# Tensor-engine warm-up matmuls on a zeroed buffer at the start of the window-block kernel

A Trainium2 kernel in raw Bass, reviewed for correctness before it was run.

## The reference

~~~python
import numpy as np
import jax
import jax.numpy as jnp
def _softmax(x, axis=-1):
    return jax.nn.softmax(x, axis=axis)
def _gelu(x):
    return jax.nn.gelu(x, approximate=True)
def _silu(x):
    return jax.nn.silu(x)
def _sigmoid(x):
    return jax.nn.sigmoid(x)
def _layernorm(x, axis=-1, eps=1e-05):
    m = jnp.mean(x, axis=axis, keepdims=True)
    v = jnp.var(x, axis=axis, keepdims=True)
    return (x - m) / jnp.sqrt(v + eps)
def _scatter_add(tgt, idx, src, axis=0):
    return tgt.at[idx].add(src)
def _segment_sum(src, seg, n):
    return jax.ops.segment_sum(src, seg, n)
kernel_name = 'mk_conv_seq_d1_conv_nchw256_r4_8e952e'
def setup_inputs(seed: int=0):
    np.random.seed(seed)
    _w = jnp.asarray
    def _rec_inputs():
        import jax
        import jax.numpy as jnp
        _gk = jax.random.key(seed)
        x = -0.000125 + 0.9999 * jax.random.normal(jax.random.fold_in(_gk, 1), (32, 64, 16, 16), jnp.float32)
        return x
    x = _rec_inputs()
    def _L0_conv_setup():
        import jax, jax.numpy as jnp
        from jax import lax
        import numpy as np
        WR = 7
        NH = 4
        FF = 3.0
        def _conv_bn(x, w, s, b, groups=1):
            y = lax.conv_general_dilated(x, w, (1, 1), 'SAME', dimension_numbers=('NCHW', 'OIHW', 'NCHW'), feature_group_count=groups)
            return y * s[None, :, None, None] + b[None, :, None, None]
        def _ffn(x, w1, s1, b1, w2, s2, b2):
            return _conv_bn(jax.nn.relu(_conv_bn(x, w1, s1, b1)), w2, s2, b2)
        def _focus(t):
            n0 = jnp.linalg.norm(t, axis=-1, keepdims=True)
            tp = t ** FF
            return tp / jnp.linalg.norm(tp, axis=-1, keepdims=True) * n0
        def _attn(xw, wq, wkv, pos, scale_p, dwc_w, dwc_b, proj_w, proj_b):
            Bw, N, C = xw.shape
            hd = C // NH
            q = xw @ wq.T
            kv = xw @ wkv.T
            k, v = (kv[..., :C], kv[..., C:])
            k = k + pos
            sc = jax.nn.softplus(scale_p)
            q = (jax.nn.relu(q) + 1e-06) / sc
            k = (jax.nn.relu(k) + 1e-06) / sc
            q, k = (_focus(q), _focus(k))
            heads = lambda t: t.reshape(Bw, N, NH, hd).transpose(0, 2, 1, 3).reshape(Bw * NH, N, hd)
            q, k, v = (heads(q), heads(k), heads(v))
            z = 1.0 / (jnp.einsum('bic,bc->bi', q, k.sum(axis=1)) + 1e-06)
            if N * N * (hd + hd) > hd * hd * (N + N):
                kv2 = jnp.einsum('bjc,bjd->bcd', k, v)
                y = jnp.einsum('bic,bcd,bi->bid', q, kv2, z)
            else:
                qk = jnp.einsum('bic,bjc->bij', q, k)
                y = jnp.einsum('bij,bjd,bi->bid', qk, v, z)
            num = int(round(N ** 0.5))
            fm = v.reshape(-1, num, num, hd).transpose(0, 3, 1, 2)
            fm = lax.conv_general_dilated(fm, dwc_w, (1, 1), 'SAME', dimension_numbers=('NCHW', 'OIHW', 'NCHW'), feature_group_count=hd)
            fm = fm + dwc_b[None, :, None, None]
            y = y + fm.transpose(0, 2, 3, 1).reshape(-1, N, hd)
            y = y.reshape(Bw, NH, N, hd).transpose(0, 2, 1, 3).reshape(Bw, N, C)
            return y @ proj_w.T + proj_b
        def _windowed_attn(x, wq, wkv, pos, scale_p, dwc_w, dwc_b, proj_w, proj_b):
            B, C, H, W = x.shape
            xh = x.transpose(0, 2, 3, 1)
            pb, pr = (-H % WR, -W % WR)
            xh = jnp.pad(xh, ((0, 0), (0, pb), (0, pr), (0, 0)))
            pH, pW = (H + pb, W + pr)
            nH, nW = (pH // WR, pW // WR)
            xw = xh.reshape(B, nH, WR, nW, WR, C).transpose(0, 1, 3, 2, 4, 5)
            xw = xw.reshape(B * nH * nW, WR * WR, C)
            xw = _attn(xw, wq, wkv, pos, scale_p, dwc_w, dwc_b, proj_w, proj_b)
            xh = xw.reshape(B, nH, nW, WR, WR, C).transpose(0, 1, 3, 2, 4, 5).reshape(B, pH, pW, C)
            return xh[:, :H, :W].transpose(0, 3, 1, 2)
        def _forward(x, dw0_w, dw0_s, dw0_b, f0_w1, f0_s1, f0_b1, f0_w2, f0_s2, f0_b2, wq, wkv, pos, scale_p, dwc_w, dwc_b, proj_w, proj_b, dw1_w, dw1_s, dw1_b, f1_w1, f1_s1, f1_b1, f1_w2, f1_s2, f1_b2):
            C = x.shape[1]
            x = x + _conv_bn(x, dw0_w, dw0_s, dw0_b, groups=C)
            x = x + _ffn(x, f0_w1, f0_s1, f0_b1, f0_w2, f0_s2, f0_b2)
            x = x + _windowed_attn(x, wq, wkv, pos, scale_p, dwc_w, dwc_b, proj_w, proj_b)
            x = x + _conv_bn(x, dw1_w, dw1_s, dw1_b, groups=C)
            x = x + _ffn(x, f1_w1, f1_s1, f1_b1, f1_w2, f1_s2, f1_b2)
            return x
        key = jax.random.key(seed)
        ks = iter(jax.random.split(key, 32))
        rn = lambda shape, s=0.02: jax.random.normal(next(ks), shape, jnp.float32) * s
        C, H, B = (64, 16, 32)
        hid, hd = (2 * C, C // NH)
        d = {'x': jax.random.normal(next(ks), (B, C, H, H), jnp.float32)}
        d.update(dw0_w=rn((C, 1, 3, 3)), dw0_s=jnp.ones(C), dw0_b=jnp.zeros(C))
        d.update(f0_w1=rn((hid, C, 1, 1)), f0_s1=jnp.ones(hid), f0_b1=jnp.zeros(hid), f0_w2=rn((C, hid, 1, 1)), f0_s2=jnp.ones(C), f0_b2=jnp.zeros(C))
        d.update(wq=rn((C, C)), wkv=rn((2 * C, C)), pos=rn((1, WR * WR, C)), scale_p=rn((1, 1, C)), dwc_w=rn((hd, 1, 5, 5)), dwc_b=jnp.zeros(hd), proj_w=rn((C, C)), proj_b=jnp.zeros(C))
        d.update(dw1_w=rn((C, 1, 3, 3)), dw1_s=jnp.ones(C), dw1_b=jnp.zeros(C))
        d.update(f1_w1=rn((hid, C, 1, 1)), f1_s1=jnp.ones(hid), f1_b1=jnp.zeros(hid), f1_w2=rn((C, hid, 1, 1)), f1_s2=jnp.ones(C), f1_b2=jnp.zeros(C))
        return d
    _L0_conv_all = _L0_conv_setup()
    _L0_conv_in = {k: v for k, v in _L0_conv_all.items() if k in ('dw0_w', 'dw0_s', 'dw0_b', 'f0_w1', 'f0_s1', 'f0_b1', 'f0_w2', 'f0_s2', 'f0_b2', 'wq', 'wkv', 'pos', 'scale_p', 'dwc_w', 'dwc_b', 'proj_w', 'proj_b', 'dw1_w', 'dw1_s', 'dw1_b', 'f1_w1', 'f1_s1', 'f1_b1', 'f1_w2', 'f1_s2', 'f1_b2')}
    del _L0_conv_all
    return {'x': x, 'L0_conv_dw0_w': _L0_conv_in['dw0_w'], 'L0_conv_dw0_s': _L0_conv_in['dw0_s'], 'L0_conv_dw0_b': _L0_conv_in['dw0_b'], 'L0_conv_f0_w1': _L0_conv_in['f0_w1'], 'L0_conv_f0_s1': _L0_conv_in['f0_s1'], 'L0_conv_f0_b1': _L0_conv_in['f0_b1'], 'L0_conv_f0_w2': _L0_conv_in['f0_w2'], 'L0_conv_f0_s2': _L0_conv_in['f0_s2'], 'L0_conv_f0_b2': _L0_conv_in['f0_b2'], 'L0_conv_wq': _L0_conv_in['wq'], 'L0_conv_wkv': _L0_conv_in['wkv'], 'L0_conv_pos': _L0_conv_in['pos'], 'L0_conv_scale_p': _L0_conv_in['scale_p'], 'L0_conv_dwc_w': _L0_conv_in['dwc_w'], 'L0_conv_dwc_b': _L0_conv_in['dwc_b'], 'L0_conv_proj_w': _L0_conv_in['proj_w'], 'L0_conv_proj_b': _L0_conv_in['proj_b'], 'L0_conv_dw1_w': _L0_conv_in['dw1_w'], 'L0_conv_dw1_s': _L0_conv_in['dw1_s'], 'L0_conv_dw1_b': _L0_conv_in['dw1_b'], 'L0_conv_f1_w1': _L0_conv_in['f1_w1'], 'L0_conv_f1_s1': _L0_conv_in['f1_s1'], 'L0_conv_f1_b1': _L0_conv_in['f1_b1'], 'L0_conv_f1_w2': _L0_conv_in['f1_w2'], 'L0_conv_f1_s2': _L0_conv_in['f1_s2'], 'L0_conv_f1_b2': _L0_conv_in['f1_b2']}
def reference(x, L0_conv_dw0_w, L0_conv_dw0_s, L0_conv_dw0_b, L0_conv_f0_w1, L0_conv_f0_s1, L0_conv_f0_b1, L0_conv_f0_w2, L0_conv_f0_s2, L0_conv_f0_b2, L0_conv_wq, L0_conv_wkv, L0_conv_pos, L0_conv_scale_p, L0_conv_dwc_w, L0_conv_dwc_b, L0_conv_proj_w, L0_conv_proj_b, L0_conv_dw1_w, L0_conv_dw1_s, L0_conv_dw1_b, L0_conv_f1_w1, L0_conv_f1_s1, L0_conv_f1_b1, L0_conv_f1_w2, L0_conv_f1_s2, L0_conv_f1_b2):
    import jax
    import jax.numpy as jnp
    def _L0_conv_ref(x, dw0_w, dw0_s, dw0_b, f0_w1, f0_s1, f0_b1, f0_w2, f0_s2, f0_b2, wq, wkv, pos, scale_p, dwc_w, dwc_b, proj_w, proj_b, dw1_w, dw1_s, dw1_b, f1_w1, f1_s1, f1_b1, f1_w2, f1_s2, f1_b2):
        import jax, jax.numpy as jnp
        from jax import lax
        import numpy as np
        WR = 7
        NH = 4
        FF = 3.0
        def _conv_bn(x, w, s, b, groups=1):
            y = lax.conv_general_dilated(x, w, (1, 1), 'SAME', dimension_numbers=('NCHW', 'OIHW', 'NCHW'), feature_group_count=groups)
            return y * s[None, :, None, None] + b[None, :, None, None]
        def _ffn(x, w1, s1, b1, w2, s2, b2):
            return _conv_bn(jax.nn.relu(_conv_bn(x, w1, s1, b1)), w2, s2, b2)
        def _focus(t):
            n0 = jnp.linalg.norm(t, axis=-1, keepdims=True)
            tp = t ** FF
            return tp / jnp.linalg.norm(tp, axis=-1, keepdims=True) * n0
        def _attn(xw, wq, wkv, pos, scale_p, dwc_w, dwc_b, proj_w, proj_b):
            Bw, N, C = xw.shape
            hd = C // NH
            q = xw @ wq.T
            kv = xw @ wkv.T
            k, v = (kv[..., :C], kv[..., C:])
            k = k + pos
            sc = jax.nn.softplus(scale_p)
            q = (jax.nn.relu(q) + 1e-06) / sc
            k = (jax.nn.relu(k) + 1e-06) / sc
            q, k = (_focus(q), _focus(k))
            heads = lambda t: t.reshape(Bw, N, NH, hd).transpose(0, 2, 1, 3).reshape(Bw * NH, N, hd)
            q, k, v = (heads(q), heads(k), heads(v))
            z = 1.0 / (jnp.einsum('bic,bc->bi', q, k.sum(axis=1)) + 1e-06)
            if N * N * (hd + hd) > hd * hd * (N + N):
                kv2 = jnp.einsum('bjc,bjd->bcd', k, v)
                y = jnp.einsum('bic,bcd,bi->bid', q, kv2, z)
            else:
                qk = jnp.einsum('bic,bjc->bij', q, k)
                y = jnp.einsum('bij,bjd,bi->bid', qk, v, z)
            num = int(round(N ** 0.5))
            fm = v.reshape(-1, num, num, hd).transpose(0, 3, 1, 2)
            fm = lax.conv_general_dilated(fm, dwc_w, (1, 1), 'SAME', dimension_numbers=('NCHW', 'OIHW', 'NCHW'), feature_group_count=hd)
            fm = fm + dwc_b[None, :, None, None]
            y = y + fm.transpose(0, 2, 3, 1).reshape(-1, N, hd)
            y = y.reshape(Bw, NH, N, hd).transpose(0, 2, 1, 3).reshape(Bw, N, C)
            return y @ proj_w.T + proj_b
        def _windowed_attn(x, wq, wkv, pos, scale_p, dwc_w, dwc_b, proj_w, proj_b):
            B, C, H, W = x.shape
            xh = x.transpose(0, 2, 3, 1)
            pb, pr = (-H % WR, -W % WR)
            xh = jnp.pad(xh, ((0, 0), (0, pb), (0, pr), (0, 0)))
            pH, pW = (H + pb, W + pr)
            nH, nW = (pH // WR, pW // WR)
            xw = xh.reshape(B, nH, WR, nW, WR, C).transpose(0, 1, 3, 2, 4, 5)
            xw = xw.reshape(B * nH * nW, WR * WR, C)
            xw = _attn(xw, wq, wkv, pos, scale_p, dwc_w, dwc_b, proj_w, proj_b)
            xh = xw.reshape(B, nH, nW, WR, WR, C).transpose(0, 1, 3, 2, 4, 5).reshape(B, pH, pW, C)
            return xh[:, :H, :W].transpose(0, 3, 1, 2)
        def _forward(x, dw0_w, dw0_s, dw0_b, f0_w1, f0_s1, f0_b1, f0_w2, f0_s2, f0_b2, wq, wkv, pos, scale_p, dwc_w, dwc_b, proj_w, proj_b, dw1_w, dw1_s, dw1_b, f1_w1, f1_s1, f1_b1, f1_w2, f1_s2, f1_b2):
            C = x.shape[1]
            x = x + _conv_bn(x, dw0_w, dw0_s, dw0_b, groups=C)
            x = x + _ffn(x, f0_w1, f0_s1, f0_b1, f0_w2, f0_s2, f0_b2)
            x = x + _windowed_attn(x, wq, wkv, pos, scale_p, dwc_w, dwc_b, proj_w, proj_b)
            x = x + _conv_bn(x, dw1_w, dw1_s, dw1_b, groups=C)
            x = x + _ffn(x, f1_w1, f1_s1, f1_b1, f1_w2, f1_s2, f1_b2)
            return x
        return _forward(x, dw0_w, dw0_s, dw0_b, f0_w1, f0_s1, f0_b1, f0_w2, f0_s2, f0_b2, wq, wkv, pos, scale_p, dwc_w, dwc_b, proj_w, proj_b, dw1_w, dw1_s, dw1_b, f1_w1, f1_s1, f1_b1, f1_w2, f1_s2, f1_b2)
    def _gn(v, G=32, eps=1e-05):
        B_, C_, H_, W_ = v.shape
        g = v.reshape(B_, G, C_ // G, H_, W_)
        m = jnp.mean(g, axis=(2, 3, 4), keepdims=True)
        s = jnp.var(g, axis=(2, 3, 4), keepdims=True)
        return ((g - m) / jnp.sqrt(s + eps)).reshape(v.shape)
    def _ln_c(v, eps=1e-06):
        m = jnp.mean(v, axis=1, keepdims=True)
        s = jnp.var(v, axis=1, keepdims=True)
        return (v - m) / jnp.sqrt(s + eps)
    def _ln_t(v, eps=1e-05):
        m = jnp.mean(v, axis=-1, keepdims=True)
        s = jnp.var(v, axis=-1, keepdims=True)
        return (v - m) / jnp.sqrt(s + eps)
    def _to_tokens(v):
        B_, C_, H_, W_ = v.shape
        return v.reshape(B_, C_, H_ * W_).transpose(0, 2, 1)
    def _from_tokens(t, like):
        B_, C_, H_, W_ = like.shape
        return t.transpose(0, 2, 1).reshape(B_, C_, H_, W_)
    x = _L0_conv_ref(x, L0_conv_dw0_w, L0_conv_dw0_s, L0_conv_dw0_b, L0_conv_f0_w1, L0_conv_f0_s1, L0_conv_f0_b1, L0_conv_f0_w2, L0_conv_f0_s2, L0_conv_f0_b2, L0_conv_wq, L0_conv_wkv, L0_conv_pos, L0_conv_scale_p, L0_conv_dwc_w, L0_conv_dwc_b, L0_conv_proj_w, L0_conv_proj_b, L0_conv_dw1_w, L0_conv_dw1_s, L0_conv_dw1_b, L0_conv_f1_w1, L0_conv_f1_s1, L0_conv_f1_b1, L0_conv_f1_w2, L0_conv_f1_s2, L0_conv_f1_b2)
    return x
_drawn_inputs = setup_inputs
def setup_inputs(seed=0):
    import zlib
    import numpy as np
    out = dict(_drawn_inputs(seed))
    spreads = {'L0_conv_dw0_s': (1.0, 0.6),
     'L0_conv_dw0_b': (0.0, 0.1),
     'L0_conv_f0_s1': (1.0, 0.6),
     'L0_conv_f0_b1': (0.0, 0.457),
     'L0_conv_f0_s2': (1.0, 0.6),
     'L0_conv_f0_b2': (0.0, 0.1),
     'L0_conv_dwc_b': (0.0, 0.535),
     'L0_conv_proj_b': (0.0, 0.1),
     'L0_conv_dw1_s': (1.0, 0.6),
     'L0_conv_dw1_b': (0.0, 0.1),
     'L0_conv_f1_s1': (1.0, 0.6),
     'L0_conv_f1_b1': (0.0, 0.531),
     'L0_conv_f1_s2': (1.0, 0.6),
     'L0_conv_f1_b2': (0.0, 0.1)}
    factors = {'L0_conv_wq': 8.0,
     'L0_conv_wkv': 6.137,
     'L0_conv_pos': 8.0,
     'L0_conv_scale_p': 8.0,
     'L0_conv_dwc_w': 8.0,
     'L0_conv_proj_w': 3.438}
    for name, (base, spread) in spreads.items():
        noise = np.random.default_rng([zlib.crc32(name.encode()), seed]).standard_normal(out[name].shape)
        drawn = base * np.exp(spread * noise) if base else spread * noise
        out[name] = jnp.asarray(drawn.astype(out[name].dtype))
    for name, factor in factors.items():
        out[name] = (out[name] * factor).astype(out[name].dtype)
    return out
~~~

## The kernel before

This version passed the check below.

Parts that the change does not touch are left out, as marked.

~~~python
from contextlib import ExitStack
import numpy as np
import concourse.bass as bass
from concourse import mybir
F32 = mybir.dt.float32
ALU = mybir.AluOpType
ACT = mybir.ActivationFunctionType
AX_X = mybir.AxisListType.X
B, C, HW, HID = 32, 64, 16, 128
NH, HD, WR = 4, 16, 7
PX = HW * HW
NG = 8
GP = 2
GC = GP * PX
NB = 4
KVB = 4
DX = [0, -1, 1]
VC = C + NH
XW = 8 * VC
RW = 10 * VC
EPS = 1e-6
WIN = 4 * WR * WR
CONSTS = [("ident", 128), ("sel", 196), ("mask0", 1), ("mask5", 5), ("mask3", 3), ("head_mask", NH), ("pad_sum", 5)]
TAPS = [("dwk_0", 192), ("dwk_1", 192), ("eye", 32), ("dws_0", 2), ("dws_1", 2)]
WEIGHTS = [("dwb_0", 1), ("dwb_1", 1), ("fb1_0", 1), ("fb1_1", 1), ("fb2_0", 1), ("fb2_1", 1), ("dwcb", 1), ("projb", 1),
# ... lines 26 to 28 left out
TABLES = [("tfull", HD * 64), ("trest", HD * 32)]
# ... lines 30 to 35 left out
CCOL, CTOT = columns(CONSTS)
ACOL, ATOT = columns(TAPS)
WCOL, WTOT = columns(WEIGHTS)
TCOL, TTOT = columns(TABLES)
# ... lines 40 to 92 left out
class Count:
    def __init__(self, sem):
        self.sem, self.n = sem, 0
    def mark(self, ins):
        ins.then_inc(self.sem, 1)
        self.n += 1
        return self.n
def window_block_kernel(nc, x, taps_in, weights, consts, tables, out):
    SLOTS = 2 * NG + 1
    QUADRANTS = [(0, 0), (1, 1), (0, 1), (1, 0)]
    mid = nc.dram_tensor("mid", [B, C, HW, HW], F32).ap()
# ... lines 104 to 107 left out
    with ExitStack() as ctx:
        def sb(name, *shape):
            return ctx.enter_context(nc.sbuf_tensor(name, list(shape), F32))
        def sem(name):
            return ctx.enter_context(nc.semaphore(name))
        ps = ctx.enter_context(nc.psum_tensor("ps", [128, 8 * 512], F32))
        def bank(k, n=1):
            return ps[:, 512 * k:512 * (k + n)]
        P_H, P_A, P_B = 2, 4, 6
# ... lines 117 to 134 left out
        dwf = sb("dwf", 96, 2, 2, 3, 32)
        x1 = sb("x1", 128, 2, GC)
        hid = sb("hid", 128, 2, 2, GC)
        x2 = sb("x2", 128, NG, GP, WIN + 64)
        w1s = sb("w1s", 128, 2, 128)
        w2s = sb("w2s", 128, 2, C)
        bsum = sb("bsum", 128, 2)
        sp = sb("sp", 128, 8, C)
        ewide = sb("ewide", 128, 10 * C)
        pose = sb("pose", 128, 2, C)
        kpad = sb("kpad", 49, 6, C)
        kpn = sb("kpn", 49, 4)
        padm = sb("padm", 128, 5, NH)
        projc = sb("projc", 128, 1)
        kraw = sb("kraw", 128, 2, 5, C)
        t1 = sb("t1", 128, 2, 2, 5, C)
        sq = sb("sq", 128, 2, 2, 5, C)
        t3 = sb("t3", 128, 2, 2, 2, 5, C)
        s6 = sb("s6", 128, 2, 2, 5, C)
        nrm = sb("nrm", 128, 4, 10)
        rat = sb("rat", 128, 2, 20)
        foc = sb("foc", 128, NG, 2, 10)
        geps = sb("geps", 128, NG, 10)
        kf = sb("kf", 128, 2, 5, C)
        vfull = sb("vfull", 128, NG, 8, VC)
        vrest = sb("vrest", 128, NG, 2, C)
        vm = sb("vm", 128, 2, 2, 5, VC)
        kvm = sb("kvm", 128, KVB, XW + RW + VC)
        qt = sb("qt", 128, KVB, GC + 8)
        yr = sb("yr", 128, 2, VC)
        den = sb("den", 128, 2, 2, 5, NH)
        y = sb("y", 128, 2, 10, C)
        fm = sb("fm", 128, 2, NG, 4, C)
        fmr = sb("fmr", 128, NG, 2, C)
        yt = sb("yt", 128, 2, GC)
        xw = sb("xw", 128, GP, PX)
        x3 = sb("x3", 128, 2, GC)
        a_in, w_in, c_in, t_in = sem("a_in"), sem("w_in"), sem("c_in"), sem("t_in")
        xc_in = [sem(f"xc_in{b}") for b in range(NB)]
        zeroed, taps_ready, scaled, set_up = sem("zeroed"), sem("taps_ready"), sem("scaled"), sem("set_up")
        abs_ready, exp_ready, u_ready, ln_ready = sem("abs_ready"), sem("exp_ready"), sem("u_ready"), sem("ln_ready")
        pad_ratio, pad_root, pads_focused, setup_ps, ones_set = (sem("pad_ratio"), sem("pad_root"), sem("pads_focused"),
                                                                 sem("setup_ps"), sem("ones_set"))
        conv_ps, x1_ready, h_ps, h_ready, f_ps, x2_ready = (sem("conv_ps"), sem("x1_ready"), sem("h_ps"), sem("h_ready"),
                                                            sem("f_ps"), sem("x2_ready"))
        qkv_ps, kraw_ready, k_ready, q_ready, v_ready, vm_ready = (sem("qkv_ps"), sem("kraw_ready"), sem("k_ready"),
                                                                   sem("q_ready"), sem("v_ready"), sem("vm_ready"))
        sq_ready, t3k_ready, t3q_ready, s6_ready, n2_ready = (sem("sq_ready"), sem("t3k_ready"), sem("t3q_ready"),
                                                              sem("s6_ready"), sem("n2_ready"))
        ratio_ready, foc_ready, kf_ready, geps_ready = sem("ratio_ready"), sem("foc_ready"), sem("kf_ready"), sem("geps_ready")
        kvx_ps, kvr_ps, kvx_ready, kvr_ready, pads_added = (sem("kvx_ps"), sem("kvr_ps"), sem("kvx_ready"),
                                                            sem("kvr_ready"), sem("pads_added"))
        qt_ps, qt_ready, z_ps, y_ready, ysum_ready = (sem("qt_ps"), sem("qt_ready"), sem("z_ps"), sem("y_ready"),
                                                      sem("ysum_ready"))
        fm_ps, fm_ready, yt_ps, yt_ready, pj_ps, x3_ready = (sem("fm_ps"), sem("fm_ready"), sem("yt_ps"), sem("yt_ready"),
                                                             sem("pj_ps"), sem("x3_ready"))
        xw_ready, mid_out, stored = sem("xw_ready"), sem("mid_out"), sem("stored")
        kfull_ready, vrest_ready = sem("kfull_ready"), sem("vrest_ready")
        dve_step = sem("dve_step")
        FM_CHUNKS = [(0, 0, 6, 7), (0, 2, None, None), (0, 1, 6, 7), (1, 0, 2, 3), (1, 1, 7, 1), (1, 2, 7, None)]
        def spare(n):
            return nextconv(n) % 2
        def place(wy, wx):
            return WR * WR * (2 * wx + wy)
        def natural(t, j):
            return t[:, PX * j:PX * j + PX].rearrange("p (h w) -> p h w", w=HW)
        def squares_of(t, j):
            return natural(t, j)[:, 0:14, 0:14].rearrange("p h (x w) -> p x h w", w=WR)
        def right_of(t):
            return t[:, 0:GC].rearrange("p (j h w) -> p j h w", j=GP, w=HW)[:, :, :, 14:16]
        def bottom_of(t, n):
            return t[:, 0:GC].rearrange("p (j h w) -> p j h w", j=GP, w=HW)[:, :, 14:16, 0:n].rearrange("p j h w -> p j w h")
        block = ctx.enter_context(nc.Block())
        @block.sync
        def _(eng):
            def rows(src, m):
                b, g = m % NB, m % NG
                dst = xc[:, b].rearrange("p k n -> p k n")
                for dy in (1, 0, 2):
                    to = slice(max(0, 1 - dy) * HW, PX - max(0, dy - 1) * HW)
                    of = slice(max(0, dy - 1) * HW, PX - max(0, 1 - dy) * HW)
                    eng.dma_start(dst[32 * dy:32 * dy + 32, :, to], by_row(src)[:, 8 * g:8 * g + 8, of]).then_inc(xc_in[b], 16)
            rows(x, 0)
            eng.dma_start(wts[:, :], weights).then_inc(w_in, 16)
            rows(x, 1)
            eng.dma_start(tab[:, :], tables).then_inc(t_in, 16)
            rows(x, 2)
            rows(x, 3)
            for m in range(NB, NG):
                eng.wait_ge(conv_ps, m - NB + 1)
                rows(x, m)
            for c in range(NG):
                if c >= 3:
                    eng.wait_ge(x2_ready, NG + c - 2)
                    eng.dma_start(by_channel(out)[c - 3], x2[:, c - 3].rearrange("p j n -> p (j n)")[:, 0:GC].rearrange("p (j n) -> p j n", j=GP)).then_inc(stored, 16)
                eng.wait_ge(x3_ready, c + 1)
                eng.dma_start(by_channel(mid)[c], x3[:, c % 2, :].rearrange("p (j n) -> p j n", j=GP)).then_inc(mid_out, 16)
                eng.wait_ge(mid_out, 16 * (c + 1))
                eng.wait_ge(conv_ps, NG + c - NB + 1)
                rows(mid, NG + c)
            for c in range(NG - 3, NG):
                eng.wait_ge(x2_ready, NG + c + 1)
                eng.dma_start(by_channel(out)[c], x2[:, c].rearrange("p j n -> p (j n)")[:, 0:GC].rearrange("p (j n) -> p j n", j=GP)).then_inc(stored, 16)
            eng.wait_ge(stored, 16 * NG)
        @block.gpsimd
        def _(eng):
            eng.memset(xc[0:32, :, :, 0:HW], 0.0).then_inc(zeroed, 1)
            eng.memset(xc[64:96, :, :, PX - HW:PX], 0.0).then_inc(zeroed, 1)
            eng.wait_ge(zeroed, 2)
            eng.memset(kvm[:, :, XW + RW:XW + RW + VC], 0.0)
            eng.memset(qt[:, :, GC:GC + 8], 0.0).then_inc(zeroed, 1)
            eng.wait_ge(c_in, 16)
            def v_masks(g):
                eng.wait_ge(vrest_ready, g + 1)
                if g >= 2:
                    eng.wait_ge(kvr_ps, g - 1)
# ... lines 251 to 274 left out
        def _(eng):
            eng.dma_start(tap[:, :], taps_in).then_inc(a_in, 16)
            eng.dma_start(cst[:, :], consts).then_inc(c_in, 16)
            def first(m):
                eng.wait_ge(conv_ps, m + 1)
                if m >= 2:
                    eng.wait_ge(h_ps, 2 * (m - 1))
                eng.activation(x1[:, m % 2, :], bank(m % 2), ACT.Identity, bias=ww(f"dwb_{m // NG}")).then_inc(x1_ready, 1)
            def hidden(m):
                for a in range(2):
# ... lines 285 to 288 left out
            def take_v(g):
                eng.wait_ge(qkv_ps, g + 1)
                eng.activation(vrest[:, g, :, :], bank(P_B, 2).rearrange("p (a n) -> p a n", a=2)[:, :, 384:448],
                               ACT.Copy).then_inc(vrest_ready, 1)
                eng.wait_ge(kfull_ready, g + 1)
# ... lines 294 to 317 left out
            def take_kv_rest(g):
                eng.wait_ge(kvr_ps, g + 1)
                if g >= KVB:
                    eng.wait_ge(z_ps, g - KVB + 1)
                src = bank(P_B, 2).rearrange("p (j n) -> p j n", j=2)[:, :, 0:5 * VC]
                dst = kvm[:, g % KVB, XW:XW + RW].rearrange("p (j n) -> p j n", j=2)
                for h in range(NH):
# ... lines 325 to 336 left out
                else:
                    src = bank(spare(5) if p0 is None else p0).rearrange("p (d s h) -> p s d h", d=HD, h=NH)
                    dst = fmr[:, gs].rearrange("p g s (d h) -> p (g s) d h", h=NH)
                    last = eng.activation(dst, src, ACT.Copy)
                last.then_inc(fm_ready, 1)
            def take_yt(c):
                eng.wait_ge(yt_ps, c + 1)
                if c >= 2:
                    eng.wait_ge(pj_ps, c - 1)
                eng.activation(yt[:, c % 2, :], bank(P_B), ACT.Copy).then_inc(yt_ready, 1)
            def take_projected(c):
                eng.wait_ge(pj_ps, c + 1)
                if c >= 1:
                    eng.wait_ge(x3_ready, c)
                eng.activation(xw[:, :, :].rearrange("p j n -> p (j n)"), bank(spare(c + 7)), ACT.Identity,
                               bias=projc[:, 0:1]).then_inc(xw_ready, 1)
            eng.wait_ge(abs_ready, 1)
            eng.activation(sp[:, 1, :], sp[:, 0, :], ACT.Exp, scale=-1.0).then_inc(exp_ready, 1)
            eng.wait_ge(u_ready, 1)
            eng.activation(sp[:, 3, :], sp[:, 2, :], ACT.Ln).then_inc(ln_ready, 1)
            for n in range(SLOTS):
                m = conv_of(n)
                if 0 <= n - 7 < NG:
                    take_yt(n - 7)
                if 0 <= n - 2 < NG:
                    sixth(n - 2)
                if m is not None:
                    first(m)
                if 0 <= n - 7 < NG:
                    take_projected(n - 7)
                if 0 <= n - 2 < NG:
                    root(n - 2)
                if 0 <= n - 1 < NG:
                    take_v(n - 1)
                if m is not None:
                    hidden(m)
                if n == 0:
                    eng.wait_ge(pad_ratio, 1)
                    eng.activation(kpn[:, 2:3], kpn[:, 3:4], ACT.Sqrt).then_inc(pad_root, 1)
                if 0 <= n - 2 < NG:
                    take_qt(n - 2)
                    take_kv_rest(n - 2)
                if n == 5:
                    take_fm(1)
                if 0 <= n - 1 < NG:
                    squares(n - 1)
                if n == 4:
                    take_fm(0)
                if n == 5:
                    take_fm(2)
                if n == 8:
                    take_fm(3)
                    take_fm(4)
                if n == 9:
                    take_fm(5)
        @block.tensor
        def _(eng):
            def conv(m, n):
                s, b = divmod(m, NG)[0], m % NB
                eng.wait_ge(xc_in[b], 48 * (m // NB + 1))
                if m % NG == 0:
                    eng.wait_ge(taps_ready, s + 1)
                if m == 0:
                    eng.wait_ge(zeroed, 2)
                if m >= 2:
                    eng.wait_ge(x2_ready, m - 1)
                if 0 <= n - 3 < NG:
                    eng.wait_ge(qt_ready, n - 2)
                if 0 <= n - 8 < NG:
                    eng.wait_ge(xw_ready, n - 7)
                if n == 6:
                    eng.wait_ge(fm_ready, 2)
                out_ps = bank(m % 2).rearrange("p (j h w) -> p j h w", j=GP, w=HW)
                for i, dx in enumerate(DX):
                    to = slice(max(0, -dx), HW - max(0, dx))
                    of = slice(max(0, dx), HW - max(0, -dx))
                    for q in range(4):
                        src = xc[:, b].rearrange("p (j q) (h w) -> p j q h w", j=GP, w=HW)[:, :, q]
                        last = eng.matmul(out_ps[32 * q:32 * q + 32, :, :, to], dwf[:, s, q % 2, i, :], src[:, :, :, of],
                                          start=(i == 0), stop=False, skip_group_check=True)
                last.then_inc(conv_ps, 1)
            def ffn1(m):
                s = m // NG
                eng.wait_ge(x1_ready, m + 1)
                if m == 0:
                    eng.wait_ge(scaled, 1)
                if m >= 1:
                    eng.wait_ge(h_ready, 2 * m)
                if m == NG:
                    eng.wait_ge(fm_ready, 4)
                for a in range(2):
                    p = slice(64 * a, 64 * a + 64)
                    eng.matmul(bank(P_H + a), w1s[p, s, :], x1[p, m % 2, :], start=True, stop=True).then_inc(h_ps, 1)
            def ffn2(m):
                s = m // NG
                for a in range(2):
                    eng.wait_ge(h_ready, 2 * m + a + 1)
                    last = eng.matmul(bank(m % 2)[64 * a:64 * a + 64], w2s[:, s, :], hid[:, m % 2, a, :], start=False, stop=True,
                                      skip_group_check=True)
                last.then_inc(f_ps, 1)
            def qkv(g):
                eng.wait_ge(x2_ready, g + 1)
                if g == 0:
                    eng.wait_ge(set_up, 1)
                    eng.wait_ge(ones_set, 1)
                if g == 1:
                    eng.wait_ge(kraw_ready, 1)
                    eng.wait_ge(q_ready, 1)
                    eng.wait_ge(v_ready, 1)
                if g >= 2:
                    eng.wait_ge(kvx_ready, g - 1)
                    eng.wait_ge(kvr_ready, g - 1)
                if g >= 5:
                    eng.wait_ge(y_ready, g - 4)
                if g >= 6:
# ... lines 452 to 456 left out
                for j in range(GP):
                    for wy in range(2):
                        for a, wx in QUADRANTS:
                            at = place(wy, wx)
                            eng.matmul(bank(P_A + a)[64 * wx:64 * wx + 64, 128 * (2 * j + wy):128 * (2 * j + wy) + 128],
                                       x2[64 * a:64 * a + 64, g, j, at:at + 64], wkv[64 * a:64 * a + 64], start=True, stop=True)
                        for a, wx in QUADRANTS:
                            at, h = place(wy, wx), j ^ wx
                            eng.matmul(bank(P_B + a)[64 * h:64 * h + 64, 64 * (2 * wx + wy):64 * (2 * wx + wy) + 64],
                                       x2[64 * a:64 * a + 64, g, j, at:at + 64], ww("wq")[64 * a:64 * a + 64], start=True, stop=True)
                for w, o in ((wkv, 320), (ww("wq"), 256)):
                    for a, j in QUADRANTS:
                        last = eng.matmul(bank(P_B + a)[64 * j:64 * j + 64, o:o + w.shape[-1]], x2[64 * a:64 * a + 64, g, j, WIN:WIN + 64],
                                          w[64 * a:64 * a + 64], start=True, stop=True)
                last.then_inc(qkv_ps, 1)
            def turn(out_ps, full, rest):
                for wx in range(2):
                    for wy in range(2):
                        for a in range(2):
                            v, at = out_ps[64 * a:64 * a + 64].rearrange("p (j n) -> p j n", j=GP), place(wy, wx)
                            eng.matmul(v[:, :, at:at + WR * WR], full(a, wx, wy), sel[:, wx], start=True, stop=True)
                ident = cc("ident").rearrange("p (j n) -> p j n", j=2)
                for a in range(2):
                    v = out_ps[64 * a:64 * a + 64].rearrange("p (j n) -> p j n", j=GP)
                    last = eng.matmul(v[:, :, WIN:PX], rest(a), ident[:, :, 0:PX - WIN], start=True, stop=True)
                return last
            def turn_q(g, n):
# ... lines 484 to 489 left out
            def key_value(g):
# ... lines 491 to 501 left out
                for j in range(GP):
                    for wy in range(2):
                        s = 2 * j + wy
                        for a, wx in QUADRANTS:
                            p = slice(64 * wx, 64 * wx + 64)
                            last = eng.matmul(bank(P_A + wx)[64 * a:64 * a + 64, VC * s:VC * s + VC], kf[p, a, s, :],
                                              vfull[p, g, 4 * a + s, :], start=True, stop=True)
                last.then_inc(kvx_ps, 1)
                eng.wait_ge(vm_ready, g + 1)
                for a, j in QUADRANTS:
                    p = slice(64 * j, 64 * j + 64)
                    last = eng.matmul(bank(P_B + j)[64 * a:64 * a + 64, 0:5 * VC], kf[p, a, 4, :],
                                      vm[p, g % 2, a].rearrange("p w c -> p (w c)"), start=True, stop=True)
                last.then_inc(kvr_ps, 1)
            def attend(g, n):
# ... lines 517 to 523 left out
                for j in range(GP):
                    for wy in range(2):
                        for a, wx in QUADRANTS:
                            p, h, s = slice(64 * a, 64 * a + 64), j ^ wx, 2 * wx + wy
                            at = VC * (4 * wx + 2 * j + wy)
                            eng.matmul(bank(P_A + a)[64 * h:64 * h + 64, VC * s:VC * s + VC], qt[p, b, PX * j + place(wy, wx):PX * j + place(wy, wx) + 64],
                                       kvm[p, b, at:at + VC], start=True, stop=True)
                for j in range(GP):
                    for s in range(2):
                        for a in range(2):
                            p, r = slice(64 * a, 64 * a + 64), 64 * j + 32 * s
                            at, of = XW + 5 * VC * j + 3 * VC * s, PX * j + WIN + 32 * s
                            last = eng.matmul(bank(P_A + a)[r:r + 32, 4 * VC:7 * VC], qt[p, b, of:of + 32],
                                              kvm[p, b, at:at + 3 * VC], start=True, stop=True)
                last.then_inc(z_ps, 1)
            def window_conv(e, n):
# ... lines 540 to 554 left out
                if part < 2:
                    for d in range(8):
                        dc = 8 * part + d
                        for wx, j in QUADRANTS:
                            p, h = slice(64 * wx, 64 * wx + 64), j ^ wx
                            src = vfull[p, gs, :, NH * dc:NH * dc + NH].rearrange("p g (a j y) h -> p (g a) j y h", a=2, j=2)[:, :, j]
                            last = eng.matmul(bank(p1 if wx else p0)[64 * h:64 * h + 64, 64 * d:64 * d + 64], tfull[p, dc, :], src,
                                              start=True, stop=True)
                else:
                    b = spare(n) if p0 is None else p0
                    for dc in range(HD):
                        for k in range(4):
                            p = slice(32 * k, 32 * k + 32)
                            last = eng.matmul(bank(b)[p, 32 * dc:32 * dc + 32], trest[p, dc, :],
                                              vrest[p, gs, :, NH * dc:NH * dc + NH].rearrange("p g a h -> p (g a) h"),
                                              start=True, stop=True)
                last.then_inc(fm_ps, 1)
            def turn_y(c, n):
# ... lines 573 to 577 left out
                t = y[:, c % 2]
                turn(bank(P_B), lambda a, wx, wy: t[:, 4 * wx + 2 * a + wy, :], lambda a: t[:, 8 + a, :]).then_inc(yt_ps, 1)
            def project(c, n):
                eng.wait_ge(yt_ready, c + 1)
# ... lines 582 to 584 left out
                for a in range(2):
                    p = slice(64 * a, 64 * a + 64)
                    last = eng.matmul(bank(spare(n))[p], ww("proj")[p], yt[p, c % 2, :], start=True, stop=True)
                last.then_inc(pj_ps, 1)
            def setup():
                eng.wait_ge(pads_focused, 1)
                eng.wait_ge(c_in, 16)
                for a in range(2):
                    eng.matmul(bank(P_A)[64 * a:64 * a + 64, 0:5], kpad[:, 5, :], cc("pad_sum", 49), start=True, stop=True)
                for a in range(2):
                    p = slice(64 * a, 64 * a + 64)
                    last = eng.matmul(bank(P_A + 1)[p, 0:1], ww("proj")[p], ww("dwcb")[p], start=True, stop=True)
                last.then_inc(setup_ps, 1)
            for n in range(SLOTS):
# ... lines 599 to 630 left out
        def _(eng):
            step = Count(dve_step)
            def link(ins):
                eng.wait_ge(dve_step, step.mark(ins))
            def scale_taps(s):
                for k in range(2):
# ... lines 637 to 642 left out
            def k_raw(g):
# ... lines 644 to 649 left out
                eng.wait_ge(vrest_ready, g + 1)
                rest = bank(P_B, 2).rearrange("p (a n) -> p a n", a=2)[:, :, 320:384]
                eng.tensor_tensor(kraw[:, :, 4, :], rest, pose[:, 1, :].unsqueeze(1).broadcast_to([128, 2, C]), ALU.add)\
                   .then_inc(kraw_ready, 1)
# ... lines 654 to 660 left out
            def q_t(g):
                eng.wait_ge(qkv_ps, g + 1)
                if g >= 1:
                    eng.wait_ge(t3q_ready, g)
                    eng.wait_ge(sq_ready, g)
                src = bank(P_B, 2).rearrange("p (a n) -> p a n", a=2)[:, :, 0:320]
                eng.scalar_tensor_tensor(t1[:, 1].rearrange("p a s c -> p a (s c)"), src, 0.0,
                                         ewide[:, :].rearrange("p (a n) -> p a n", a=2), ALU.max, ALU.add).then_inc(q_ready, 1)
# ... lines 669 to 700 left out
                    eng.wait_ge(z_ps, g - KVB + 1)
                src = bank(P_A, 2).rearrange("p (x n) -> p x n", x=2)[:, :, 0:4 * VC].rearrange("p x (s h) -> p x s h", h=NH)
                dst = kvm[:, g % KVB, 0:XW].rearrange("p (x s h) -> p x s h", x=2, h=NH)
                by = cc("head_mask").unsqueeze(1).unsqueeze(1).broadcast_to([128, 2, 4 * VC // NH, NH])
                eng.tensor_tensor(dst, src, by, ALU.mult).then_inc(kvx_ready, 1)
            def add_pads(g):
                eng.wait_ge(kvr_ready, g + 1)
                v = kvm[:, g % KVB, XW:XW + RW].rearrange("p (j w c) -> p j w c", j=2, w=5)[:, :, :, C:VC]
                eng.tensor_tensor(v, v, padm[:, :, :].unsqueeze(1).broadcast_to([128, 2, 5, NH]), ALU.add).then_inc(pads_added, 1)
            def second(m):
                s, g = divmod(m, NG)
                eng.wait_ge(f_ps, m + 1)
                src, by = bank(m % 2), bsum[:, s:s + 1]
                if s == 1:
                    eng.tensor_scalar(x2[:, g].rearrange("p j n -> p (j n)")[:, 0:GC], src, by, None, ALU.add).then_inc(x2_ready, 1)
                    return
                for j in range(GP):
                    eng.tensor_scalar(x2[:, g, j, 0:WIN].rearrange("p (x h w) -> p x h w", x=2, w=WR), squares_of(src, j),
                                      by, None, ALU.add)
                eng.tensor_scalar(x2[:, g, :, WIN:WIN + 32].rearrange("p j (h w) -> p j h w", w=2), right_of(src), by, None, ALU.add)
                eng.tensor_scalar(x2[:, g, :, WIN + 32:WIN + 64].rearrange("p j (w h) -> p j w h", h=2), bottom_of(src, HW),
                                  by, None, ALU.add).then_inc(x2_ready, 1)
            def take_y(g):
                eng.wait_ge(z_ps, g + 1)
                if g >= 2:
                    eng.wait_ge(yt_ps, g - 1)
                z = bank(P_A, 2).rearrange("p (a n) -> p a n", a=2)
                zr = z[:, :, 4 * VC:7 * VC].rearrange("p a (w c) -> p a w c", c=VC)
                eng.wait_ge(geps_ready, g + 1)
                e = geps[:, g, :].rearrange("p (a s) -> p a s", a=2).unsqueeze(3).broadcast_to([128, 2, 5, NH])
                link(eng.tensor_scalar(yr[:, :, :], zr[:, :, 0, :], cc("mask3")[:, 0:1], None, ALU.mult))
                for w in range(1, 3):
                    link(eng.scalar_tensor_tensor(yr[:, :, :], zr[:, :, w, :], cc("mask3")[:, w:w + 1], yr[:, :, :], ALU.mult, ALU.add))
                full = z[:, :, 0:4 * VC].rearrange("p a (s c) -> p a s c", c=VC)
                eng.tensor_tensor(den[:, 0, :, 0:4, :], full[:, :, :, C:VC], e[:, :, 0:4, :], ALU.add)
                link(eng.tensor_tensor(den[:, 0, :, 4, :], yr[:, :, C:VC], e[:, :, 4, :], ALU.add))
                link(eng.reciprocal(den[:, 1], den[:, 0]))
                r = den[:, 1].unsqueeze(3).broadcast_to([128, 2, 5, HD, NH])
                dst = y[:, g % 2, 0:8, :].rearrange("p (x a y) (d h) -> p a x y d h", x=2, a=2, h=NH)
                for a in range(2):
                    for wx in range(2):
                        eng.tensor_tensor(dst[:, a, wx], full[:, a, 2 * wx:2 * wx + 2, 0:C].rearrange("p y (d h) -> p y d h", h=NH),
                                          r[:, a, 2 * wx:2 * wx + 2], ALU.mult)
                eng.tensor_tensor(y[:, g % 2, 8:10, :].rearrange("p a (d h) -> p a d h", h=NH),
                                  yr[:, :, 0:C].rearrange("p a (d h) -> p a d h", h=NH), r[:, :, 4], ALU.mult).then_inc(y_ready, 1)
            def third(c):
                eng.wait_ge(xw_ready, c + 1)
                if c >= 2:
                    eng.wait_ge(mid_out, 16 * (c - 1))
                dst = x3[:, c % 2, :]
                for j in range(GP):
                    eng.tensor_tensor(squares_of(dst, j), xw[:, j, 0:WIN].rearrange("p (x h w) -> p x h w", x=2, w=WR),
                                      x2[:, c, j, 0:WIN].rearrange("p (x h w) -> p x h w", x=2, w=WR), ALU.add)
                eng.tensor_tensor(right_of(dst), xw[:, :, WIN:WIN + 32].rearrange("p j (h w) -> p j h w", w=2),
                                  x2[:, c, :, WIN:WIN + 32].rearrange("p j (h w) -> p j h w", w=2), ALU.add)
                eng.tensor_tensor(bottom_of(dst, 14), xw[:, :, WIN + 32:PX].rearrange("p j (w h) -> p j w h", h=2),
                                  x2[:, c, :, WIN + 32:PX].rearrange("p j (w h) -> p j w h", h=2), ALU.add).then_inc(x3_ready, 1)
            eng.wait_ge(a_in, 16)
            scale_taps(0)
            eng.wait_ge(w_in, 16)
            link(eng.tensor_scalar(sp[:, 4, :], ww("scale"), -1.0, None, ALU.mult))
            eng.tensor_tensor(sp[:, 0, :], ww("scale"), sp[:, 4, :], ALU.max).then_inc(abs_ready, 1)
            for s in range(2):
                eng.tensor_tensor(w1s[:, s, :], ww(f"w1_{s}"), ww(f"s1_{s}"), ALU.mult)
                last = eng.tensor_tensor(w2s[:, s, :], ww(f"w2_{s}"), ww(f"s2_{s}"), ALU.mult)
            last.then_inc(scaled, 1)
            eng.wait_ge(exp_ready, 1)
            eng.tensor_scalar(sp[:, 2, :], sp[:, 1, :], 1.0, None, ALU.add).then_inc(u_ready, 1)
            for s in range(2):
                last = eng.tensor_tensor(bsum[:, s:s + 1], ww(f"dwb_{s}"), ww(f"fb2_{s}"), ALU.add)
            step.mark(last)
            eng.wait_ge(u_ready, 1)
            link(eng.tensor_scalar(sp[:, 5, :], sp[:, 2, :], 1.0, None, ALU.subtract))
            link(eng.tensor_scalar(sp[:, 6, :], sp[:, 5, :], 0.0, None, ALU.is_equal))
            link(eng.tensor_tensor(sp[:, 5, :], sp[:, 5, :], sp[:, 6, :], ALU.add))
            link(eng.reciprocal(sp[:, 5, :], sp[:, 5, :]))
            link(eng.tensor_tensor(sp[:, 5, :], sp[:, 5, :], sp[:, 1, :], ALU.mult))
            eng.wait_ge(ln_ready, 1)
            link(eng.tensor_tensor(sp[:, 6, :], sp[:, 3, :], sp[:, 6, :], ALU.add))
            link(eng.tensor_tensor(sp[:, 6, :], sp[:, 6, :], sp[:, 5, :], ALU.mult))
            link(eng.scalar_tensor_tensor(sp[:, 7, :], ww("scale"), 0.0, sp[:, 6, :], ALU.max, ALU.add))
            link(eng.reciprocal(sp[:, 0, :], sp[:, 7, :]))
            inv = sp[:, 0, :]
            eng.tensor_tensor(ww("wk"), ww("wk"), inv, ALU.mult)
            eng.tensor_tensor(ww("wq"), ww("wq"), inv, ALU.mult)
            eng.tensor_tensor(pose[:, 0, :], ww("pos_full"), inv, ALU.mult)
            eng.tensor_tensor(pose[:, 1, :], ww("pos_rest"), inv, ALU.mult)
            last = eng.tensor_scalar(ewide[:, :].rearrange("p (s c) -> p s c", c=C), inv.unsqueeze(1).broadcast_to([128, 10, C]), EPS,
                                     None, ALU.mult)
            link(last)
            eng.tensor_tensor(pose[:, :, :], pose[:, :, :], ewide[:, 0:2 * C].rearrange("p (k c) -> p k c", k=2), ALU.add)
            last = eng.tensor_scalar(kpad[:, 1, :], ww("pos", 49), 0.0, EPS, ALU.max, ALU.add)
            link(last)
            eng.tensor_tensor(kpad[:, 2, :], kpad[:, 1, :], sp[0:49, 0, :], ALU.mult).then_inc(set_up, 1)
            eng.wait_ge(set_up, 1)
            second(0)
            link(eng.tensor_tensor(kpad[:, 3, :], kpad[:, 2, :], kpad[:, 2, :], ALU.mult))
            link(eng.tensor_reduce(kpn[:, 0:1], kpad[:, 3, :], AX_X, ALU.add))
            link(eng.tensor_tensor(kpad[:, 4, :], kpad[:, 2, :], kpad[:, 3, :], ALU.mult))
            link(eng.tensor_tensor(kpad[:, 3, :], kpad[:, 4, :], kpad[:, 4, :], ALU.mult))
            link(eng.tensor_reduce(kpn[:, 1:2], kpad[:, 3, :], AX_X, ALU.add))
            link(eng.reciprocal(kpn[:, 1:2], kpn[:, 1:2]))
            eng.tensor_tensor(kpn[:, 3:4], kpn[:, 0:1], kpn[:, 1:2], ALU.mult).then_inc(pad_ratio, 1)
            eng.wait_ge(c_in, 16)
            eng.tensor_copy(vfull[:, :, :, C:VC].rearrange("p g s h -> p (g s) h"),
                            cc("mask0").unsqueeze(2).broadcast_to([128, NG * 8, NH]))
            eng.tensor_copy(vm[:, :, :, :, C:VC].rearrange("p b a w h -> p (b a) w h"),
                            cc("mask5").unsqueeze(1).unsqueeze(3).broadcast_to([128, 4, 5, NH]))
            eng.wait_ge(pad_root, 1)
            eng.tensor_scalar(kpad[:, 5, :], kpad[:, 4, :], kpn[:, 2:3], None, ALU.mult).then_inc(pads_focused, 1)
            eng.wait_ge(setup_ps, 1)
            eng.tensor_tensor(padm[:, :, :], bank(P_A)[:, 0:5].unsqueeze(2).broadcast_to([128, 5, NH]),
                              cc("head_mask").unsqueeze(1).broadcast_to([128, 5, NH]), ALU.mult)
            eng.tensor_tensor(projc[:, :], bank(P_A + 1)[:, 0:1], ww("projb"), ALU.add).then_inc(ones_set, 1)
            for n in range(1, SLOTS):
# ... lines 816 to 838 left out
def kernel(**inputs):
# ... lines 840 to 888 left out
    aps = [nc.dram_tensor(n, a.shape, mybir.dt.from_np(a.dtype), kind="ExternalInput").ap() for n, a in arrays.items()]
    out = nc.dram_tensor("out", f["x"].shape, F32, kind="ExternalOutput").ap()
# ... lines 891 to 894 left out
~~~

## The change

The tensor engine starts at half clock and only speeds up after a few microseconds of sustained work, and it is idle while the first input DMAs arrive. The change fills that gap with six full-size 128x128x512 matmuls whose result nobody uses. Their operand is half of `x1`, zeroed by the vector engine as its first instruction and announced on a new semaphore `warm`. The result goes to PSUM bank 7, which no real work needs until the first `qkv`.

~~~diff
--- before.py
+++ after.py
@@ -189,9 +189,9 @@
         fm_ps, fm_ready, yt_ps, yt_ready, pj_ps, x3_ready = (sem("fm_ps"), sem("fm_ready"), sem("yt_ps"), sem("yt_ready"),
                                                              sem("pj_ps"), sem("x3_ready"))
         xw_ready, mid_out, stored = sem("xw_ready"), sem("mid_out"), sem("stored")
         kfull_ready, vrest_ready = sem("kfull_ready"), sem("vrest_ready")
-        dve_step = sem("dve_step")
+        dve_step, warm = sem("dve_step"), sem("warm")
         FM_CHUNKS = [(0, 0, 6, 7), (0, 2, None, None), (0, 1, 6, 7), (1, 0, 2, 3), (1, 1, 7, 1), (1, 2, 7, None)]
         def spare(n):
             return nextconv(n) % 2
         def place(wy, wx):
@@ -390,8 +390,11 @@
                 if n == 9:
                     take_fm(5)
         @block.tensor
         def _(eng):
+            eng.wait_ge(warm, 1)
+            for _ in range(6):
+                eng.matmul(bank(P_B + 1), x1[:, 0, 0:128], x1[:, 0, :], start=True, stop=True)
             def conv(m, n):
                 s, b = divmod(m, NG)[0], m % NB
                 eng.wait_ge(xc_in[b], 48 * (m // NB + 1))
                 if m % NG == 0:
@@ -754,8 +757,9 @@
                 eng.tensor_tensor(right_of(dst), xw[:, :, WIN:WIN + 32].rearrange("p j (h w) -> p j h w", w=2),
                                   x2[:, c, :, WIN:WIN + 32].rearrange("p j (h w) -> p j h w", w=2), ALU.add)
                 eng.tensor_tensor(bottom_of(dst, 14), xw[:, :, WIN + 32:PX].rearrange("p j (w h) -> p j w h", h=2),
                                   x2[:, c, :, WIN + 32:PX].rearrange("p j (w h) -> p j w h", h=2), ALU.add).then_inc(x3_ready, 1)
+            eng.memset(x1[:, 0, :], 0.0).then_inc(warm, 1)
             eng.wait_ge(a_in, 16)
             scale_taps(0)
             eng.wait_ge(w_in, 16)
             link(eng.tensor_scalar(sp[:, 4, :], ww("scale"), -1.0, None, ALU.mult))
~~~

## The check

The check is the build for the chip, then a run in the instruction-level simulator with its race detector on. The run must end, and the outputs must be finite and agree with the reference within bounds. The ways it can end:

A. it passes
B. a data race: two accesses to the same memory (SBUF, PSUM or DRAM) that nothing orders, a PSUM bank conflict among them
C. a semaphore race: a wait that different increments can meet, or an increment or clear that is not ordered with a wait and can change what the wait sees
D. deadlock or hang: instructions wait on each other for ever, whether the build finds the cycle, the simulator stops, or the run times out
E. NaN or inf turns up in an output or on the way
F. wrong values: finite, but they differ from the reference by more than the check allows
G. a read of memory that was never written or still holds another tile's data, or an access out of bounds
H. the build refuses the kernel: no space, an operand or instruction that the hardware rules do not allow, or a check of the builder such as low-precision accumulation
I. the chip stops the program with an error

## The review, before the run

The change adds three pieces: a memset on the vector engine, a wait with six matmuls on the tensor engine, and one semaphore. The buffers at stake are `x1[:, 0, :]` and PSUM bank 7.

**`x1` half 0, write before read.** `eng.memset(x1[:, 0, :], 0.0).then_inc(warm, 1)` covers all 128 partitions and all 512 columns. The matmuls read `x1[:, 0, 0:128]` and `x1[:, 0, :]`, both inside that range. `eng.wait_ge(warm, 1)` stands before the first of them, so no unwritten byte is read and zeros go in.

**`x1` half 0, reuse by the scalar engine.** This place deserves the least trust, because the warm-up matmuls carry no increment of their own. The next writer is `first(0)`, which writes `x1[:, m % 2, :]` with m = 0 after `eng.wait_ge(conv_ps, m + 1)`. The first `conv_ps` increment sits on the last matmul of `conv(0)`, which the tensor engine issues after all six warm-up matmuls.

Matmuls complete in program order, as the Trainium skill's TensorE page says, so that increment covers the earlier reads. The passing version already relies on this: `rows` refills `xc[:, b]` after `conv_ps`, although only the last of the twelve matmuls in `conv` increments it.

The write-after-write from memset to `first(0)` follows the chain memset, `warm`, tensor engine, `conv_ps`, scalar engine. `first(2)` waits for `h_ps >= 2`, as before. The vector engine touches `x1` nowhere else in the code shown.

**PSUM bank 7.** `P_B + 1` is 7. The first visible consumers of banks 6 and 7 are `take_v`, `k_raw` and `q_t` for g = 0. `take_v` and `q_t` wait directly on `qkv_ps >= 1`; `k_raw`'s visible read of bank 7 waits on `vrest_ready`, which `take_v` raises after that.

That increment comes from a later tensor instruction, so neither the vector nor the scalar engine can be in bank 7 during the warm-up. The set-up block reads only `bank(P_A)` and `bank(P_A + 1)`, which are banks 4 and 5. `conv` uses banks 0 and 1, and `ffn1` uses 2 and 3.

The six writes to the same bank come from one engine in order, with one full-array tile. The accumulating matmuls in `conv` already write one region repeatedly without a wait.

**Written-bits.** Each warm-up matmul has `start=True, stop=True`, so no group stays open. The visible `qkv`, `key_value` and `window_conv` matmuls on bank 7 also start afresh. By the Trainium skill's PSUM page such a start clears the bits of the bank and quadrants and overwrites, so leftover zeros are never accumulated into.

**Semaphore counts.** `warm` has one increment and one wait for 1, with no clear and no loop. The semaphores visible in the source come to about 65, against the 256 on the core, of which some are reserved. `dve_step` is not marked by the memset, so the `link` counts do not shift.

**Deadlock.** The memset is the vector engine's first instruction, ahead of `eng.wait_ge(a_in, 16)`, and waits for nothing. The tensor engine's new wait therefore always ends. No other wait value changed.

**Build rules.** The stationary operand is 128 x 128 and the moving operand 128 x 512. The output is 512 fp32 columns, exactly one bank. Both operands are F32 from partition 0. No SBUF or PSUM is added.

**Names.** `for _ in range(6)` binds a local inside the decorated function and shadows nothing used there. `bank`, `P_B` and `x1` are defined before the block.

**Timing.** The warm-up may delay `conv(0)` if its data arrives early. Every real dependence is still held by the same semaphores, so this costs time only.

**Numerics.** No value that reaches `mid` or `out` depends on the warm-up result. `x1` half 0 is fully overwritten by `first(0)` before `ffn1(0)` waits for `x1_ready >= 1`.

Chances: A 94%, B 2%, C 0.5%, D 0.5%, E 0.5%, F 0.5%, G 0.5%, H 1%, I 0.5%.

Forecast: A.

## The result

The version passed the check. It also gave the right result on a Trainium2 chip.

## An earlier try

An earlier version of this change failed with a data race:

~~~text
RaceCondition: Serialization hazard (Pool instruction with Q7 core 4 writing SBUF partitions 64-79 then Pool instruction with Q7 core 0 writing SBUF partitions 64-79): the earlier instruction is Pool instruction #5 and engine Pool is only synchronized with Pool instructions through #4 when the current instruction issues; two Q7 cores both reading, or both writing, the same 16 SBUF partitions at the same time can corrupt data and hang the Pool engine (seen on trn2 hardware). Make the Pool engine wait for the earlier instruction's completion before it issues the current one.
Earlier instruction:
I-157 :  PL Memset out=[dt.float32@x1_set:[[1024, 128], [1, 512]]] mode=Const constant=0  update:S[warm]++1
Current instruction:
I-159 :  PL Memset out=[dt.float32@xc_set+524528:[[8192, 32], [256, 32], [1, 16]]] mode=Const constant=0  update:S[zeroed]++1
~~~

From that version to this one:

~~~diff
--- before.py
+++ after.py
@@ -232,19 +232,18 @@
                 eng.wait_ge(mid_out, 16 * (c + 1))
                 eng.wait_ge(conv_ps, NG + c - NB + 1)
                 rows(mid, NG + c)
             for c in range(NG - 3, NG):
                 eng.wait_ge(x2_ready, NG + c + 1)
                 eng.dma_start(by_channel(out)[c], x2[:, c].rearrange("p j n -> p (j n)")[:, 0:GC].rearrange("p (j n) -> p j n", j=GP)).then_inc(stored, 16)
             eng.wait_ge(stored, 16 * NG)
         @block.gpsimd
         def _(eng):
-            eng.memset(x1[:, 0, :], 0.0).then_inc(warm, 1)
             eng.memset(xc[0:32, :, :, 0:HW], 0.0).then_inc(zeroed, 1)
             eng.memset(xc[64:96, :, :, PX - HW:PX], 0.0).then_inc(zeroed, 1)
             eng.wait_ge(zeroed, 2)
             eng.memset(kvm[:, :, XW + RW:XW + RW + VC], 0.0)
             eng.memset(qt[:, :, GC:GC + 8], 0.0).then_inc(zeroed, 1)
             eng.wait_ge(c_in, 16)
             def v_masks(g):
                 eng.wait_ge(vrest_ready, g + 1)
                 if g >= 2:
@@ -753,18 +752,19 @@
                     eng.wait_ge(mid_out, 16 * (c - 1))
                 dst = x3[:, c % 2, :]
                 for j in range(GP):
                     eng.tensor_tensor(squares_of(dst, j), xw[:, j, 0:WIN].rearrange("p (x h w) -> p x h w", x=2, w=WR),
                                       x2[:, c, j, 0:WIN].rearrange("p (x h w) -> p x h w", x=2, w=WR), ALU.add)
                 eng.tensor_tensor(right_of(dst), xw[:, :, WIN:WIN + 32].rearrange("p j (h w) -> p j h w", w=2),
                                   x2[:, c, :, WIN:WIN + 32].rearrange("p j (h w) -> p j h w", w=2), ALU.add)
                 eng.tensor_tensor(bottom_of(dst, 14), xw[:, :, WIN + 32:PX].rearrange("p j (w h) -> p j w h", h=2),
                                   x2[:, c, :, WIN + 32:PX].rearrange("p j (w h) -> p j w h", h=2), ALU.add).then_inc(x3_ready, 1)
+            eng.memset(x1[:, 0, :], 0.0).then_inc(warm, 1)
             eng.wait_ge(a_in, 16)
             scale_taps(0)
             eng.wait_ge(w_in, 16)
             link(eng.tensor_scalar(sp[:, 4, :], ww("scale"), -1.0, None, ALU.mult))
             eng.tensor_tensor(sp[:, 0, :], ww("scale"), sp[:, 4, :], ALU.max).then_inc(abs_ready, 1)
             for s in range(2):
                 eng.tensor_tensor(w1s[:, s, :], ww(f"w1_{s}"), ww(f"s1_{s}"), ALU.mult)
                 last = eng.tensor_tensor(w2s[:, s, :], ww(f"w2_{s}"), ww(f"s2_{s}"), ALU.mult)
             last.then_inc(scaled, 1)
~~~

## Which parts matter

Each of these was run through the same check:

- the change without its part at lines 394 to 394 (from `def conv(m, n):`) of the kernel before: passed the check
- the change without its part at lines 758 to 758 (from `eng.wait_ge(a_in, 16)`) of the kernel before: deadlocked ("DeadlockException: Deadlock detected! / simulate(): machine quiescent with 57 timeline(s) still parked — deadlock: /   core 0 I-164: parked on SemWait { wait: SyncWait { sync_type: semaphore, id: 162, ant_name: Some("vrest_ready"), wait_mode: sem_ge_imm, wait_value: Some(1), wait_reg: None }, receive_overhead_ns: 35 }")

## Why

The change holds because one wait protects the warm-up operand, and the tensor engine's program order, together with the existing waits on `conv_ps` and `qkv_ps`, covers the reuse of that operand and of bank 7.

**Operand.** `eng.memset(x1[:, 0, :], 0.0).then_inc(warm, 1)` writes all 128 partitions and 512 columns that the six matmuls read, and `eng.wait_ge(warm, 1)` stands before them. A memset of fewer columns would leave part of the moving operand unwritten (not run).

**Memset position.** The memset is the first instruction the vector engine issues. The run without it shows what the wait depends on: with `wait_ge(warm, 1)` left at the head of the tensor program and nothing raising `warm`, the kernel deadlocks.

The reported timeline is parked on `vrest_ready` at 1, which is downstream. In code order, `warm` blocks the tensor engine before any `qkv`, `take_v(0)` on the scalar engine needs `qkv_ps`, and in the code shown only `take_v` raises `vrest_ready`. The vector engine's own program reaches `second(0)`, which waits for `f_ps`, before any `k_raw`. The printed waiter is therefore most likely `v_masks(0)` on the Pool engine, though the message names no engine.

By the same chain, a memset placed after `second(0)` would deadlock: the vector engine would wait for a tensor engine that waits for it (not run).

**Memset engine.** The earlier try issued the same memset on the Pool engine and failed as a data race. Its `x1` memset covers 128 partitions; the second `xc` memset covers 32 partitions from 64 (524528 is 64 × 8192 + 240).

The message puts core 4 on partitions 64-79 in the first and core 0 on the same partitions in the second, with no wait for the first. The two tensors are different, so this was a clash of cores over partitions, not of bytes. The two `xc` memsets, on partitions 0-31 and 64-95, do not overlap in partitions. `eng.wait_ge(zeroed, 2)` stands between them and the 128-partition memset of `kvm`.

On the vector engine the new memset takes no part in that rule. Keeping it on Pool with a wait after it is not run.

**Reuse of `x1` half 0.** `first(0)` overwrites it after `conv_ps` reaches 1. That increment is on the last matmul of `conv(0)`, behind the warm-up matmuls on the same engine, so the reads are done.

The run without the warm-up block also passed. There nothing waits on `warm`, so some other chain ordered the memset before `first(0)`. The scalar engine waits for `abs_ready` and `u_ready`, which vector instructions after the memset raise, before it reaches `first(0)`; these are candidates. `conv(0)` waits for `taps_ready`, which is another, but the line that raises it is left out.

**Bank 7.** Its visible readers for g = 0 come after `qkv_ps`, raised later by the tensor engine. Each warm-up matmul has `start=True, stop=True`, and the `qkv` matmuls start afresh, so the zeros add to nothing.

**Not settled.** Wait and matmuls were removed together, so matmuls without the wait are not run. That block can go without changing the verdict, so the check says nothing about whether it saves time. No timing is shown.

## On a chip

The version gave the right result on a Trainium2 chip, so correctness there is shown for that run. Whether six fp32 matmuls on zeros release the clock gate is not: the Trainium skill's page "TensorE: Matmul & The Clock Gate" puts the change at about 3.4 µs of sustained activity in a free-running window, and no timing was shown.

## The review in hindsight

The forecast was right. The deciding step was the reuse argument: the increment on the last matmul of `conv(0)` "covers the earlier reads", checked against `first(0)`, the next visible writer of that half.

The deadlock paragraph was also sound: "The memset is the vector engine's first instruction, ahead of `eng.wait_ge(a_in, 16)`, and waits for nothing." The run without the memset confirms that this instruction is what frees the tensor engine.

One check was thin. The review never asked why it matters that the vector engine issues the memset. The passing Pool code already showed `eng.wait_ge(zeroed, 2)` between memsets of 32 partitions and one of 128, a hint that Pool memsets in which different cores write the same 16 partitions need ordering. That gap did not affect the verdict on this version.

## What to carry to other kernels

When a fill is added to initialise a scratch operand, check the issuing engine as well as the bytes. On the Pool engine, back-to-back instructions over different partition ranges can put two cores on the same 16 partitions even when the tensors differ, and where both cores read, or both write, those partitions, the later instruction needs a wait for the earlier or an explicit drain before it. When a wait is put at the head of an engine's program, confirm that its increment sits before anything on the other engine that depends on this one. In a deadlock report, trace the parked semaphore back to a wait that nothing can satisfy or to a cycle of waits, since the printed one may be far downstream.
